# Layer-0 projection bias added as a three-row bf16 product, with the split prepared in the constants stage and the weight-load counts adjusted

A Trainium2 kernel in raw Bass, reviewed for correctness before it was run.

## The reference

~~~python
import numpy as np
import jax
import jax.numpy as jnp
def _softmax(x, axis=-1):
    return jax.nn.softmax(x, axis=axis)
def _gelu(x):
    return jax.nn.gelu(x, approximate=True)
def _silu(x):
    return jax.nn.silu(x)
def _sigmoid(x):
    return jax.nn.sigmoid(x)
def _layernorm(x, axis=-1, eps=1e-05):
    m = jnp.mean(x, axis=axis, keepdims=True)
    v = jnp.var(x, axis=axis, keepdims=True)
    return (x - m) / jnp.sqrt(v + eps)
def _scatter_add(tgt, idx, src, axis=0):
    return tgt.at[idx].add(src)
def _segment_sum(src, seg, n):
    return jax.ops.segment_sum(src, seg, n)
kernel_name = 'mk_gnn_preln_d4_gnn_r16_d17c29'
def setup_inputs(seed: int=0):
    np.random.seed(seed)
    _w = jnp.asarray
    def _rec_inputs():
        import jax
        import jax.numpy as jnp
        _gk = jax.random.key(seed)
        x = -0.0003713 + 1 * jax.random.normal(jax.random.fold_in(_gk, 1), (6250, 256), jnp.float32)
        _s = jax.random.randint(jax.random.fold_in(_gk, 2), (50000,), 0, 6250, jnp.int32)
        _d = jax.random.randint(jax.random.fold_in(_gk, 3), (50000,), 0, 6250, jnp.int32)
        _loop = jnp.arange(6250, dtype=jnp.int32)
        src = jnp.concatenate([_s, _d, _loop])
        dst = jnp.concatenate([_d, _s, _loop])
        _o = jnp.argsort(dst, stable=True)
        src = src[_o]
        dst = dst[_o]
        edge_type_8 = jax.random.randint(jax.random.fold_in(_gk, 13), (106250,), 0, 8, jnp.int32)
        return (x, src, dst, edge_type_8)
    x, src, dst, edge_type_8 = _rec_inputs()
    def _L0_gnn_setup():
        import jax, jax.numpy as jnp
        import numpy as np
        N_NODES = 3125
        N_EDGES = 50000
        DIM = 256
        HEADS = 8
        DIM_OUT = 32
        key = jax.random.key(seed)
        ks = jax.random.split(key, 9)
        s = 1.0 / np.sqrt(DIM)
        inner = HEADS * DIM_OUT
        return {'x': jax.random.normal(ks[0], (N_NODES, DIM), dtype=jnp.float32), 'Wq': jax.random.uniform(ks[1], (DIM, inner), jnp.float32, -s, s), 'bq': jax.random.uniform(ks[2], (inner,), jnp.float32, -s, s), 'Wk': jax.random.uniform(ks[3], (DIM, inner), jnp.float32, -s, s), 'bk': jax.random.uniform(ks[4], (inner,), jnp.float32, -s, s), 'Wv': jax.random.uniform(ks[5], (DIM, inner), jnp.float32, -s, s), 'bv': jax.random.uniform(ks[6], (inner,), jnp.float32, -s, s), 'src': jax.random.randint(ks[7], (N_EDGES,), 0, N_NODES), 'dst': jax.random.randint(ks[8], (N_EDGES,), 0, N_NODES)}
    _L0_gnn_all = _L0_gnn_setup()
    _L0_gnn_in = {k: v for k, v in _L0_gnn_all.items() if k in ('Wq', 'bq', 'Wk', 'bk', 'Wv', 'bv')}
    del _L0_gnn_all
    def _L1_gnn_setup():
        import jax, jax.numpy as jnp
        import numpy as np
        N = 3125
        DIM = 256
        E = 50000
        def _srgnn_conv(x, W, b, src, dst, num_nodes):
            xl = x @ W.T + b
            msgs = xl[src]
            agg = jax.ops.segment_sum(msgs, dst, num_segments=num_nodes)
            cnt = jax.ops.segment_sum(jnp.ones((src.shape[0],), x.dtype), dst, num_segments=num_nodes)
            return agg / jnp.maximum(cnt, 1.0)[:, None]
        key = jax.random.key(seed)
        ks = jax.random.split(key, 11)
        stdv = 1.0 / np.sqrt(DIM)
        u = lambda k, shape: jax.random.uniform(k, shape, jnp.float32, -stdv, stdv)
        hidden = jax.random.normal(ks[0], (N, DIM), jnp.float32)
        edge_index = jax.random.randint(ks[1], (2, E), 0, N, jnp.int64)
        return {'hidden': hidden, 'edge_index': edge_index, 'W_in': u(ks[2], (DIM, DIM)), 'b_in': u(ks[3], (DIM,)), 'W_out': u(ks[4], (DIM, DIM)), 'b_out': u(ks[5], (DIM,)), 'W_ih': u(ks[6], (3 * DIM, 2 * DIM)), 'b_ih': u(ks[7], (3 * DIM,)), 'W_hh': u(ks[8], (3 * DIM, DIM)), 'b_hh': u(ks[9], (3 * DIM,))}
    _L1_gnn_all = _L1_gnn_setup()
    _L1_gnn_in = {k: v for k, v in _L1_gnn_all.items() if k in ('W_in', 'b_in', 'W_out', 'b_out', 'W_ih', 'b_ih', 'W_hh', 'b_hh')}
    del _L1_gnn_all
    def _L2_gnn_setup():
        import jax, jax.numpy as jnp
        import numpy as np
        N = 3125
        E = 50000
        DIN = 256
        DOUT = 256
        R = 8
        key = jax.random.key(seed)
        k1, k2, k3, k4, k5, k6 = jax.random.split(key, 6)
        h = jax.random.normal(k1, (N, DIN), dtype=jnp.float32)
        weight = jax.random.normal(k2, (R, DIN, DOUT), dtype=jnp.float32) * (1.0 / np.sqrt(DIN))
        sl_w = jax.random.normal(k3, (DOUT, DIN), dtype=jnp.float32) * (1.0 / np.sqrt(DIN))
        sl_b = jax.random.normal(k4, (DOUT,), dtype=jnp.float32) * 0.01
        edge_index = jax.random.randint(k5, (2, E), 0, N, dtype=jnp.int32)
        edge_type = jax.random.randint(k6, (E,), 0, R, dtype=jnp.int32)
        return {'h': h, 'weight': weight, 'sl_w': sl_w, 'sl_b': sl_b, 'edge_index': edge_index, 'edge_type': edge_type, 'num_nodes': N}
    _L2_gnn_all = _L2_gnn_setup()
    _L2_gnn_in = {k: v for k, v in _L2_gnn_all.items() if k in ('weight', 'sl_w', 'sl_b')}
    del _L2_gnn_all
    def _L3_gnn_setup():
        import jax, jax.numpy as jnp
        import numpy as np
        N_NODES = 6250
        N_EDGES = 100000
        D_IN = 256
        HEADS = 8
        D_HEAD = 32
        NEG_SLOPE = 0.2
        BN_EPS = 1e-05
        key = jax.random.key(seed)
        ks = jax.random.split(key, 8)
        x = jax.random.normal(ks[0], (N_NODES, D_IN), dtype=jnp.float32)
        edge_index = jax.random.randint(ks[1], (2, N_EDGES), 0, N_NODES, dtype=jnp.int32)
        W = jax.random.normal(ks[2], (D_IN, HEADS * D_HEAD), dtype=jnp.float32) / np.sqrt(D_IN)
        att_src = jax.random.normal(ks[3], (HEADS, D_HEAD), dtype=jnp.float32) / np.sqrt(D_HEAD)
        att_dst = jax.random.normal(ks[4], (HEADS, D_HEAD), dtype=jnp.float32) / np.sqrt(D_HEAD)
        bias = jax.random.normal(ks[5], (HEADS * D_HEAD,), dtype=jnp.float32) * 0.01
        gamma = jnp.ones((HEADS * D_HEAD,), dtype=jnp.float32)
        beta = jnp.zeros((HEADS * D_HEAD,), dtype=jnp.float32)
        return {'x': x, 'edge_index': edge_index, 'W': W, 'att_src': att_src, 'att_dst': att_dst, 'bias': bias, 'gamma': gamma, 'beta': beta}
    _L3_gnn_all = _L3_gnn_setup()
    _L3_gnn_in = {k: v for k, v in _L3_gnn_all.items() if k in ('W', 'att_src', 'att_dst', 'bias', 'gamma', 'beta')}
    del _L3_gnn_all
    return {'x': x, 'src': src, 'dst': dst, 'edge_type_8': edge_type_8, 'L0_gnn_Wq': _L0_gnn_in['Wq'], 'L0_gnn_bq': _L0_gnn_in['bq'], 'L0_gnn_Wk': _L0_gnn_in['Wk'], 'L0_gnn_bk': _L0_gnn_in['bk'], 'L0_gnn_Wv': _L0_gnn_in['Wv'], 'L0_gnn_bv': _L0_gnn_in['bv'], 'L1_gnn_W_in': _L1_gnn_in['W_in'], 'L1_gnn_b_in': _L1_gnn_in['b_in'], 'L1_gnn_W_out': _L1_gnn_in['W_out'], 'L1_gnn_b_out': _L1_gnn_in['b_out'], 'L1_gnn_W_ih': _L1_gnn_in['W_ih'], 'L1_gnn_b_ih': _L1_gnn_in['b_ih'], 'L1_gnn_W_hh': _L1_gnn_in['W_hh'], 'L1_gnn_b_hh': _L1_gnn_in['b_hh'], 'L2_gnn_weight': _L2_gnn_in['weight'], 'L2_gnn_sl_w': _L2_gnn_in['sl_w'], 'L2_gnn_sl_b': _L2_gnn_in['sl_b'], 'L3_gnn_W': _L3_gnn_in['W'], 'L3_gnn_att_src': _L3_gnn_in['att_src'], 'L3_gnn_att_dst': _L3_gnn_in['att_dst'], 'L3_gnn_bias': _L3_gnn_in['bias'], 'L3_gnn_gamma': _L3_gnn_in['gamma'], 'L3_gnn_beta': _L3_gnn_in['beta']}
def reference(x, src, dst, edge_type_8, L0_gnn_Wq, L0_gnn_bq, L0_gnn_Wk, L0_gnn_bk, L0_gnn_Wv, L0_gnn_bv, L1_gnn_W_in, L1_gnn_b_in, L1_gnn_W_out, L1_gnn_b_out, L1_gnn_W_ih, L1_gnn_b_ih, L1_gnn_W_hh, L1_gnn_b_hh, L2_gnn_weight, L2_gnn_sl_w, L2_gnn_sl_b, L3_gnn_W, L3_gnn_att_src, L3_gnn_att_dst, L3_gnn_bias, L3_gnn_gamma, L3_gnn_beta):
    import jax
    import jax.numpy as jnp
    def _L0_gnn_ref(x, Wq, bq, Wk, bk, Wv, bv, src, dst):
        import jax, jax.numpy as jnp
        import numpy as np
        N_NODES = 3125
        N_EDGES = 50000
        DIM = 256
        HEADS = 8
        DIM_OUT = 32
        n = x.shape[0]
        q = (x @ Wq + bq).reshape(n, HEADS, DIM_OUT)
        k = (x @ Wk + bk).reshape(n, HEADS, DIM_OUT)
        v = (x @ Wv + bv).reshape(n, HEADS, DIM_OUT)
        scores = jnp.einsum('ehd,ehd->eh', q[src], k[dst]) / jnp.sqrt(jnp.asarray(DIM_OUT, dtype=x.dtype))
        m = jax.ops.segment_max(scores, dst, num_segments=n)
        m = jnp.where(jnp.isfinite(m), m, 0.0)
        e = jnp.exp(scores - m[dst])
        z = jax.ops.segment_sum(e, dst, num_segments=n)
        p = e / jnp.maximum(z[dst], 1e-16)
        out = jax.ops.segment_sum(v[src] * p[:, :, None], dst, num_segments=n)
        return out.reshape(n, HEADS * DIM_OUT)
    def _L1_gnn_ref(hidden, edge_index, W_in, b_in, W_out, b_out, W_ih, b_ih, W_hh, b_hh):
        import jax, jax.numpy as jnp
        import numpy as np
        N = 3125
        DIM = 256
        E = 50000
        def _srgnn_conv(x, W, b, src, dst, num_nodes):
            xl = x @ W.T + b
            msgs = xl[src]
            agg = jax.ops.segment_sum(msgs, dst, num_segments=num_nodes)
            cnt = jax.ops.segment_sum(jnp.ones((src.shape[0],), x.dtype), dst, num_segments=num_nodes)
            return agg / jnp.maximum(cnt, 1.0)[:, None]
        src, dst = (edge_index[0], edge_index[1])
        n = hidden.shape[0]
        input_in = _srgnn_conv(hidden, W_in, b_in, src, dst, n)
        input_out = _srgnn_conv(hidden, W_out, b_out, dst, src, n)
        inputs = jnp.concatenate([input_in, input_out], axis=-1)
        gi = inputs @ W_ih.T + b_ih
        gh = hidden @ W_hh.T + b_hh
        i_r, i_i, i_n = jnp.split(gi, 3, axis=-1)
        h_r, h_i, h_n = jnp.split(gh, 3, axis=-1)
        reset_gate = jax.nn.sigmoid(i_r + h_r)
        input_gate = jax.nn.sigmoid(i_i + h_i)
        new_gate = jnp.tanh(i_n + reset_gate * h_n)
        return (1.0 - input_gate) * hidden + input_gate * new_gate
    def _L2_gnn_ref(h, weight, sl_w, sl_b, edge_index, edge_type, num_nodes):
        import jax, jax.numpy as jnp
        import numpy as np
        N = 3125
        E = 50000
        DIN = 256
        DOUT = 256
        R = 8
        src, dst = (edge_index[0], edge_index[1])
        hW = jnp.einsum('nd,rde->rne', h, weight)
        msg = hW[edge_type, src]
        m = jax.ops.segment_sum(msg, dst, num_segments=num_nodes)
        deg = jax.ops.segment_sum(jnp.ones_like(dst, dtype=h.dtype), dst, num_segments=num_nodes)
        deg = jnp.maximum(deg, 1.0)[:, None]
        return h @ sl_w.T + sl_b + m / deg
    def _L3_gnn_ref(x, edge_index, W, att_src, att_dst, bias, gamma, beta):
        import jax, jax.numpy as jnp
        import numpy as np
        N_NODES = 6250
        N_EDGES = 100000
        D_IN = 256
        HEADS = 8
        D_HEAD = 32
        NEG_SLOPE = 0.2
        BN_EPS = 1e-05
        N = x.shape[0]
        H, D = att_src.shape
        xh = (x @ W).reshape(N, H, D)
        a_src = jnp.einsum('nhd,hd->nh', xh, att_src)
        a_dst = jnp.einsum('nhd,hd->nh', xh, att_dst)
        loops = jnp.arange(N, dtype=edge_index.dtype)
        src = jnp.concatenate([edge_index[0], loops])
        dst = jnp.concatenate([edge_index[1], loops])
        e = jax.nn.leaky_relu(a_src[src] + a_dst[dst], NEG_SLOPE)
        m = jax.ops.segment_max(e, dst, num_segments=N)
        e = jnp.exp(e - m[dst])
        denom = jax.ops.segment_sum(e, dst, num_segments=N)
        alpha = e / denom[dst]
        msg = xh[src] * alpha[:, :, None]
        out = jax.ops.segment_sum(msg, dst, num_segments=N).reshape(N, H * D) + bias
        mean = jnp.mean(out, axis=0)
        var = jnp.var(out, axis=0)
        out = (out - mean) * jax.lax.rsqrt(var + BN_EPS) * gamma + beta
        return out + x
    edge_index = jnp.stack([src, dst])
    h = jnp.maximum(_layernorm(x, axis=-1), 0.0)
    x = x + _L0_gnn_ref(h, L0_gnn_Wq, L0_gnn_bq, L0_gnn_Wk, L0_gnn_bk, L0_gnn_Wv, L0_gnn_bv, src, dst)
    h = jnp.maximum(_layernorm(x, axis=-1), 0.0)
    x = x + _L1_gnn_ref(h, edge_index, L1_gnn_W_in, L1_gnn_b_in, L1_gnn_W_out, L1_gnn_b_out, L1_gnn_W_ih, L1_gnn_b_ih, L1_gnn_W_hh, L1_gnn_b_hh)
    h = jnp.maximum(_layernorm(x, axis=-1), 0.0)
    x = x + _L2_gnn_ref(h, L2_gnn_weight, L2_gnn_sl_w, L2_gnn_sl_b, edge_index, edge_type_8, 6250)
    h = jnp.maximum(_layernorm(x, axis=-1), 0.0)
    x = x + _L3_gnn_ref(h, edge_index, L3_gnn_W, L3_gnn_att_src, L3_gnn_att_dst, L3_gnn_bias, L3_gnn_gamma, L3_gnn_beta)
    return x
_drawn_inputs = setup_inputs
def setup_inputs(seed=0):
    import zlib
    import numpy as np
    out = dict(_drawn_inputs(seed))
    spreads = {'L3_gnn_gamma': (1.0, 0.2), 'L3_gnn_beta': (0.0, 0.1)}
    factors = {'L0_gnn_Wq': 4.43,
     'L0_gnn_bq': 8.0,
     'L0_gnn_Wk': 4.563,
     'L0_gnn_bk': 8.0,
     'L1_gnn_b_in': 8.0,
     'L1_gnn_b_out': 7.361,
     'L1_gnn_b_ih': 4.593,
     'L1_gnn_b_hh': 6.729,
     'L2_gnn_sl_b': 8.0,
     'L3_gnn_bias': 8.0}
    for name, (base, spread) in spreads.items():
        noise = np.random.default_rng([zlib.crc32(name.encode()), seed]).standard_normal(out[name].shape)
        drawn = base * np.exp(spread * noise) if base else spread * noise
        out[name] = jnp.asarray(drawn.astype(out[name].dtype))
    for name, factor in factors.items():
        out[name] = (out[name] * factor).astype(out[name].dtype)
    return out
~~~

## The kernel before

This version passed the check below.

Parts that the change does not touch are left out, as marked.

~~~python
from contextlib import ExitStack
import numpy as np
import concourse.bass as bass
from concourse import mybir
F32, I32, U8, BF16 = mybir.dt.float32, mybir.dt.int32, mybir.dt.uint8, mybir.dt.bfloat16
ALU, ACT, AX = mybir.AluOpType, mybir.ActivationFunctionType, mybir.AxisListType
DVE = mybir.EngineType.DVE
PE = mybir.EngineType.PE
P = 128
N, D, HEADS, DH, RELS, EDGES = 6250, 256, 8, 32, 8, 106250
TILES = 50
NP = TILES * P
COLS = 16 * -(-EDGES // (16 * P))
SLOTS = 880
GROUP = 8
RING = 16
ITERS = SLOTS // RING
ACCW = D + HEADS
KHW = D + 1
ROW = 2 * D + HEADS
BIG = 2.0 ** 126
HW = DH + 1
MIDS = 4 * D
# ... lines 24 to 49 left out
def build(nc, ctx, a, out):
    def sb(name, shape, dt=F32):
        return ctx.enter_context(nc.sbuf_tensor(name, shape, dt))
    def sem(name):
        return ctx.enter_context(nc.semaphore(name))
    def dram(name, shape, dt=F32):
        return nc.dram_tensor(name, shape, dt).ap()
# ... lines 57 to 74 left out
    kh3 = kh[:, :].rearrange("p (t f) -> p t f", f=KHW)
    rows = sb("rows", [P, RING, ROW])
    oh = sb("oh", [P, 2, GROUP, P])
    oht = sb("oht", [P, 2, GROUP, P])
    mnode = sb("mnode", [P, TILES * HEADS])
    m3 = mnode[:, :].rearrange("p (t h) -> p t h", h=HEADS)
    bcast = kh[:, 1024:1024 + 5 * D]
    adst_at = 6400
    adst = kh[:, adst_at:adst_at + TILES * HEADS]
    adst_parts = kh[:, adst_at:adst_at + 3 * TILES * HEADS].rearrange("p (k t h) -> p k t h", k=3, h=HEADS)
    own = kh[:, 2560:2560 + TILES * HEADS]
    own3 = own.rearrange("p (t h) -> p t h", h=HEADS)
    adst3 = adst.rearrange("p (t h) -> p t h", h=HEADS)
    src_i = sb("src_i", [P, SLOTS], I32)
    rel_i = sb("rel_i", [P, SLOTS], I32)
    dl = sb("dl", [P, SLOTS])
    last = sb("last", [P, SLOTS])
    new_tile = sb("new_tile", [P, SLOTS], U8)
    shared = sb("shared", [P, SLOTS // GROUP * P], U8)
    starts = shared[0:HEADS * GROUP, :].rearrange("p (g e) -> p g e", e=P)
    tile_i = shared[64:65, 0:4 * SLOTS].bitcast(I32)
    out_tile_i = shared[64:65, 4 * SLOTS:8 * SLOTS].bitcast(I32)
    wts = sb("wts", [P, 22 * D])
    brow = oht[0:1, :, :, :].rearrange("p h g e -> p (h g e)")
    ident, iota_row = sb("ident", [P, P]), sb("iota_row", [P, P])
    ones = sb("ones", [P, P])
    rdeg = sb("rdeg", [P, TILES])
    small = sb("small", [P, 64])
    psum = ctx.enter_context(nc.psum_tensor("psum", [P, 8, 512], F32))
    stage = sem("stage")
    ring = [sem(f"ring{b}") for b in range(RING)]
    def landed(use):
        return 16 * (use + 2)
    waits = {e: sem(f"waits_{e}") for e in ("dve",)}
    def waited(eng, name):
        eng.sem_inc(waits[name], 1)
    def now(i, p, n=2):
        return n * i + p + n + 1
    def prev(i, p, n=2):
        return n * i + p + 1
    progs = {k: [] for k in ("sync", "gpsimd", "vector", "scalar", "tensor")}
    def stage_of(**parts):
        for k in progs:
            progs[k].append(parts.get(k))
    weights_sem = sem("weights")
    weights = [0]
    KEYS, EROWS = 1024, P * COLS // 1024
    FIRST_K, LAST_K = 10, 17
    TILE_BIT, NODE_BIT = 24, 16
# ... lines 124 to 130 left out
    MASKS = 4
    mask = [kh[0:EROWS, 8 * KEYS + k * KEYS // 2:8 * KEYS + (k + 1) * KEYS // 2].bitcast(BF16) for k in range(MASKS)]
    PROWS = P - EROWS
    PBLK = KEYS // P
    pads = kh_i[0:PROWS, 10 * KEYS:11 * KEYS].rearrange("r (b j) -> r b j", j=P)
    idle = kh[0:PROWS, 11 * KEYS:12 * KEYS].rearrange("r (b j) -> r b j", j=P)
    idle_i = kh_i[0:PROWS, 7 * KEYS:8 * KEYS].rearrange("r (b j) -> r b j", j=P)
    tcount = wts[:, 0:PROWS * PBLK]
    tile1_pad = wts[0:PROWS, 256:256 + PBLK]
    tile1_pad_i = small[0:PROWS, 16:16 + PBLK].bitcast(I32)
    n_i, rest_i, pad_i = (wts[0:PROWS, 288 + 16 * k:288 + 16 * k + PBLK].bitcast(I32) for k in range(3))
    pad_f = wts[0:PROWS, 336:336 + PBLK]
    part_f = wts[:, 352:353]
    part_i = wts[:, 353:354].bitcast(I32)
    PHASES = LAST_K - FIRST_K
    bit_i = wts[:, 360:360 + PHASES + 1].bitcast(I32)
    turn_i = wts[:, 376:376 + PHASES].bitcast(I32)
    turn_f = small[:, 0:PHASES]
    sign0 = small[:, 8:9]
    CONSTS = 8
    one_b = small[:, 10:11].bitcast(BF16)[:, 0:1]
    loaded = sem("loaded")
    consts = sem("consts")
    v_own = Chain(sem("v_own"))
    mask_ready, mask_used = sem("mask_ready"), sem("mask_used")
    cnt_ready, pads_ps, pads_ready, pads_in = sem("cnt_ready"), sem("pads_ps"), sem("pads_ready"), sem("pads_in")
    cols_ready, cols_turned, upper_kept = sem("cols_ready"), sem("cols_turned"), sem("upper_kept")
    def const_sync(sp):
        for to, name in ((u_dst, "dst"), (u_src, "src"), (u_typ, "typ")):
            sp.dma_start(to, a[name].rearrange("p c -> (p c)").rearrange("(r k) -> r k", k=KEYS)).then_inc(loaded, 16)
        sp.wait_ge(pads_ready, 1)
        sp.dma_start(keys_i[0][EROWS:P, :], pads.rearrange("r b j -> r (b j)")).then_inc(pads_in, 16)
        sp.wait_ge(pads_in, 16)
    def const_gpsimd(pool):
        g = nc.gpsimd
        for b in range(RING):
            pool.dma_start(oh[:, 0, b, 0:8] if b < GROUP else oh[:, 1, b - GROUP, 0:8],
                           a["x"][0:P, 0:8]).then_inc(ring[b], 16)
        imprecise = dict(allow_small_or_imprecise_dtypes=True)
        g.iota(iota_row[:, :], [[1, P]], base=0, channel_multiplier=0, **imprecise).then_inc(consts, 1)
        g.iota(part_f, [[1, 1]], base=0, channel_multiplier=1, **imprecise).then_inc(consts, 1)
        g.iota(tile1_pad, [[1, PBLK]], base=1, channel_multiplier=PBLK, **imprecise).then_inc(consts, 1)
        g.memset(one_b, 1.0).then_inc(consts, 1)
        g.memset(tcount, 0.0).then_inc(consts, 1)
        g.memset(ones[:, :], 1.0).then_inc(consts, 1)
        g.memset(ident[:, :], 0.0).then_inc(consts, 1)
        pool.wait_ge(consts, CONSTS - 1)
        g.affine_select(out=ident[:, :], in_=ident[:, :], compare_op=ALU.not_equal, fill=1.0,
                        base=0, pattern=[[-1, P]], channel_multiplier=1).then_inc(consts, 1)
        for b in range(RING):
            pool.wait_ge(ring[b], landed(-1))
        clear_sums(pool)
    def blocks(ap, d):
        return ap.rearrange("p (n w d) -> p n w d", w=2, d=d)
    def merge(c, to, of, d, flip=False, hi=None):
        v = nc.vector
        lo, hi = blocks(of, d)[:, :, 0], blocks(of, d)[:, :, 1] if hi is None else hi
        to_lo, to_hi = blocks(to, d)[:, :, 0], blocks(to, d)[:, :, 1]
        c.step(v.tensor_tensor(to_lo, lo, hi[:, :, ::-1] if flip else hi, ALU.min))
        c.then(v.tensor_tensor(to_hi, hi, lo[:, :, ::-1] if flip else lo, ALU.max))
    def ps_cols(half):
        return psum[:, 2 * half:2 * half + 2, :].rearrange("p b c -> p (b c)")
    def upper(half, d):
        return kh[:, 9 * KEYS + half * KEYS // 2:9 * KEYS + (half + 1) * KEYS // 2].rearrange("p (n d) -> p n d", d=d)
    def const_vector(dve):
        v, c = nc.vector, v_own.bind(dve)
        dve.wait_ge(loaded, 48)
        c.then(v.tensor_scalar(tile1_i, u_dst, float(P), None, ALU.add))
        c.then(v.tensor_scalar(tile1_i, tile1_i, 7, None, ALU.logical_shift_right))
        c.then(v.tensor_scalar(tile1_b, tile1_i, 1.0, None, ALU.mult))
        for t in range(TILES - 1):
# ... lines 202 to 209 left out
        dve.wait_ge(consts, CONSTS)
        c.step(v.tensor_copy(part_i, part_f))
        c.then(v.tensor_scalar(tile1_pad, tile1_pad, 63.0, None, ALU.min))
        c.step(v.tensor_copy(tile1_pad_i, tile1_pad))
        for m in range(PHASES):
# ... lines 215 to 226 left out
        c.then(v.tensor_copy(pad_f, pad_i))
        c.then(v.tensor_tensor(idle, iota_row[0:PROWS, :].unsqueeze(1).to_broadcast([PROWS, PBLK, P]),
                               pad_f.unsqueeze(2).to_broadcast([PROWS, PBLK, P]), ALU.is_ge))
        c.step(v.tensor_scalar(idle_i, idle, 63.0, None, ALU.mult))
        c.then(v.tensor_copy(pads, tile1_pad_i.unsqueeze(2).to_broadcast([PROWS, PBLK, P])))
# ... lines 232 to 265 left out
    SORTED = (sum(range(1, FIRST_K + 1)) + sum(range(FIRST_K + 1, LAST_K + 1)) + PHASES) % 2
# ... lines 267 to 290 left out
    GROUPS = SLOTS // GROUP
# ... lines 292 to 298 left out
    def clear_sums(pool):
        nc.gpsimd.memset(acc[:, :], 0.0).then_inc(sums_clear, 1)
    flags_set = sem("flags_set")
    flags_out = sem("flags_out")
# ... lines 303 to 348 left out
    TI = TILES // 2
# ... lines 350 to 369 left out
    def tile_loop(eng, lo, step, count=None):
        def both(i, final=False):
            step(i, 0, i, 1)
            step(i, 1, None if final else i + 1, 0)
# ... lines 374 to 377 left out
        if count:
            v_own.leave(TI - 1)
        both(lo + TI - 1, True)
    def stream(sp, lo, table, outputs, used):
        def load(i, p):
# ... lines 383 to 390 left out
        with sp.Fori(lo, lo + TI - 1) as i:
            for p in range(2):
                step(i, p, True)
        for p in range(2):
            step(lo + TI - 1, p, False)
    def stats_of(dve, c, i, p, x):
        c.then(nc.vector.bn_stats(stats[p], x[p]))
# ... lines 398 to 403 left out
    def normalise(dve, c, i, p, x):
        dve.wait_ge(std_ready, now(i, p))
        c.then(nc.vector.reciprocal(rsd[p], sd[p]))
        nc.vector.tensor_scalar(nb[p], x[p], mv[p][:, 0:1], rsd[p], ALU.subtract,
                                ALU.mult).then_inc(norm_ready, 1)
    def turn(pe, i, p):
        pe.wait_ge(norm_ready, now(i, p))
        for k in range(2):
            mm = nc.tensor.transpose(psum[:, p, k * P:(k + 1) * P], nb[p][:, k * P:(k + 1) * P], ident[:, :])
        mm.then_inc(turn_ps, 1)
    def turned_relu(act, ip, p):
        act.wait_ge(turn_ps, now(ip, p))
        nc.scalar.activation(ht[p], psum[:, p, 0:D], ACT.Relu).then_inc(ht_ready, 1)
    def project(to, p, w, width, at, size, bias=None):
        for k in range(2):
            mm = nc.tensor.matmul(to, ht[p][:, k * P:(k + 1) * P], w[:, k * width + at:k * width + at + size],
                                  start=k == 0, stop=bias is None and k == 1)
        if bias is not None:
            mm = nc.tensor.matmul(to, ones[0:1, :], bias, start=False, stop=True)
        return mm
    def load_weights(sp, *pairs):
        for to, of in pairs:
            sp.dma_start(to, of).then_inc(weights_sem, 16)
    def kmajor(w, k):
        return w.rearrange("(k p) n -> p k n", p=P)
    W0 = 3 * D
    qv = carve(ROW)
    qv_ps = sem("qv_ps")
    scale_q = 1.0 / float(np.sqrt(DH))
    def l0_sync(sp):
        load_weights(sp, (wts[:, 0:2 * W0].rearrange("p (k n) -> p k n", k=2), kmajor(a["w0"], 2)),
                     (brow[:, 0:W0], a["b0"]))
        def outputs(i, p):
            sp.wait_ge(a_ready, now(i, p))
            sp.dma_start(tile_rows(qv_tab, 2 * i + p), qv[p]).then_inc(out_a[p], 16)
        def store_hots(first, to):
            for g in range(first, to):
                sp.wait_ge(hot_made, g + 1)
                sp.dma_start(hots[g * P:(g + 1) * P, :], hot_buf[g % HOTS]).then_inc(hots_out[g % HOTS], 16)
        def load(i, p):
            sp.wait_ge(b_ready, prev(i, p))
            sp.dma_start(xb[p], tile_rows(a["x"], 2 * i + p)).then_inc(x_in[p], 16)
        stored = 0
        load(0, 0)
        load(0, 1)
        for i in range(TI):
            for p in range(2):
                if i + 1 < TI:
                    load(i + 1, p)
                upto = (2 * i + p) * GROUPS // TILES
# ... lines 454 to 461 left out
    def l0_vector(dve):
# ... lines 463 to 471 left out
        def hot(g):
            if g >= HOTS:
                dve.wait_ge(hots_out[g % HOTS], 16 * (g // HOTS))
            nc.vector.tensor_tensor(
                hot_buf[g % HOTS].rearrange("p (g e) -> p g e", e=P),
                iota_row[:, :].unsqueeze(1).to_broadcast([P, GROUP, P]),
                dl[:, g * GROUP:(g + 1) * GROUP].unsqueeze(2).to_broadcast([P, GROUP, P]),
                ALU.is_equal).then_inc(hot_made, 1)
        prepare(0, 0)
# ... lines 481 to 489 left out
    def l0_scalar(act):
# ... lines 491 to 495 left out
                prepare(ni, np_)
            act.wait_ge(qv_ps, now(i, p))
            act.wait_ge(out_a[p], 16 * (i + 1))
            nc.scalar.mul(qv[p][:, 0:D], psum[:, 2 + p, 0:D], scale_q)
            nc.scalar.copy(heads_of(qv[p][:, D:]), by_head(psum[:, 2 + p, D:2 * D])).then_inc(a_ready, 1)
        for p in range(2):
            nc.scalar.copy(ends_of(qv[p][:, D:]), ones[:, 0:HEADS])
        prepare(0, 0)
        tile_loop(act, 0, step)
    def l0_tensor(pe):
        def step(i, p, ni, np_):
            pe.wait_ge(ht_ready, now(i, p))
            pe.wait_ge(a_ready, prev(i, p))
            project(psum[:, 2 + p, :], p, wts, W0, 0, 2 * D, brow[:, 0:2 * D]).then_inc(qv_ps, 1)
            if ni is not None:
                turn(pe, ni, np_)
            pe.wait_ge(dve_evac, prev(i, p))
            project(psum[:, 4 + p, 0:D], p, wts, W0, 2 * D, D, brow[:, 2 * D:3 * D]).then_inc(proj_ps, 1)
        pe.wait_ge(weights_sem, 32)
        turn(pe, 0, 0)
        tile_loop(pe, 0, step)
    HOTS = 6
    hot_made, hots_out = sem("hot_made"), [sem(f"hots_out{b}") for b in range(HOTS)]
    oht_flat = oht[:, :, :, :].rearrange("p h g e -> p (h g e)")
    hot_at = [oh[:, b // 2, 4 * (b % 2):4 * (b % 2) + 4].rearrange("p g e -> p (g e)") for b in range(4)]
    hot_buf = [ap.bitcast(BF16) for ap in (*hot_at, oht_flat[:, W0:W0 + 512], oht_flat[:, W0 + 512:W0 + 1024])]
    stage_of(sync=l0_sync, vector=l0_vector, scalar=l0_scalar, tensor=l0_tensor)
    oh_ready, agg_done, acc_done = sem("oh_ready"), sem("agg_done"), sem("acc_done")
    def gather(pool, j, b, table, width, index, together=1):
        if b % together == 0:
            pool.wait_ge(agg_done, prev(j, b + together - 1, RING))
        nc.gpsimd.indirect_dma_start(rows[:, b, 0:width], None, table,
                                     bass.IndirectOffsetOnAxis(index, 0)).then_inc(ring[b], 16)
    def slot_tiles(engine, s0, count=RING, of=tile_i):
        _, tiles = nc.values_load_multi_w_load_instructions(
            of[0:1, bass.ds(s0, count)], engines=[engine], min_val=0, max_val=TILES - 1,
            skip_runtime_bounds_check_because="a minimum with TILES - 1 made them")
        return tiles
    def one_hots(dve, j, s0, h, to=oh, local=dl):
        if to is oh:
            dve.wait_ge(agg_done, prev(j, h * GROUP + GROUP - 1, RING))
        nc.vector.tensor_tensor(
            to[:, h], iota_row[:, :].unsqueeze(1).to_broadcast([P, GROUP, P]),
            local[:, bass.ds(s0 + h * GROUP, GROUP)].unsqueeze(2).to_broadcast([P, GROUP, P]),
            ALU.is_equal).then_inc(oh_ready, 1)
    def aggregate(pe, j, b, at, width, banks=(6, 7)):
        pe.wait_ge(acc_done, now(j, b - len(banks), RING))
        nc.tensor.matmul(psum[:, banks[b % len(banks)], 0:width], oh[:, b // GROUP, b % GROUP],
                         rows[:, b, at:at + width], start=True, stop=True).then_inc(agg_done, 1)
    def accumulate(dve, j, b, tile, width, banks=(6, 7), sums=acc3):
        dve.wait_ge(agg_done, now(j, b, RING))
        dve.wait_ge(acc_done, now(j, b - 1, RING))
        to = sums[:, bass.ds(tile, 1), 0:width].rearrange("p a f -> p (a f)")
        nc.vector.tensor_tensor(to, to, psum[:, banks[b % len(banks)], 0:width], ALU.add).then_inc(acc_done, 1)
    oht_ps, oht_sb, oht16_sb, wide_ready = sem("oht_ps"), sem("oht_sb"), sem("oht16_sb"), sem("wide_ready")
    key_ps, pair_used = sem("key_ps"), sem("pair_used")
# ... lines 552 to 565 left out
    GH = GROUP * HEADS
    score = att_place(GH)
    shift = att_place(GH)
    BESTW, TOPW = GROUP * (HEADS + 1), 9 * HEADS
# ... lines 570 to 617 left out
    def attention(k, ka, dot, table, width, vat):
# ... lines 619 to 750 left out
        def keep_turned(act, j, h):
# ... lines 752 to 754 left out
            if dot:
                act.wait_ge(key_ps, prev(i, 4 * h + 3, 8))
                nc.scalar.copy(oht[:, h].rearrange("p g e -> p (g e)"), ps_turn).then_inc(oht_sb, 1)
            nc.scalar.copy(oht16[:, h].rearrange("p g e -> p (g e)"), ps_turn).then_inc(oht16_sb, 1)
        def source_scores(act, j, h):
# ... lines 760 to 842 left out
        def scan_scores(dve, j, h):
            i = j - shift_j
            dve.wait_ge(score_ps, now(i, h))
            dve.wait_ge(seg_ready, now(i, h))
            nc.vector.tensor_tensor_scan(run[h], seg[h], ps_score, -BIG, ALU.add, ALU.max).then_inc(scan_ready, 1)
        def take_best(dve, c, j, h):
            dve.wait_ge(back_ps, now(j - shift_j, h))
# ... lines 850 to 854 left out
        def update_maxima(dve, c, j, h, between=lambda: None):
# ... lines 856 to 876 left out
            c.then(v.tensor_tensor_scan(top[h][:, ::-1], mark[h][:, 1:9 * HEADS + 1][:, ::-1], ahead[h][:, ::-1],
                                        -BIG, ALU.add, ALU.max))
            v.tensor_tensor(mold[h], h9(found[h])[:, :, 0], h9(top[h])[:, :, 0], ALU.subtract).then_inc(fall_ready, 1)
            split(c, v, [both3[h][:, 2 * k * TOPW:(2 * k + 1) * TOPW] for k in range(3)], TOPW).then_inc(max_ready, 1)
        def shift_scores(dve, c, j, h):
# ... lines 882 to 884 left out
            if dot:
                c.then(v.tensor_reduce(sh(peak[h]), ps_max.rearrange("p s k h -> p s h k"), axis=AX.X, op=ALU.add))
                v.tensor_tensor(sh(shift[h]), own_score, sh(peak[h]), ALU.subtract).then_inc(shifted, 1)
                return
            part = edge_both[h].rearrange("p (s b h) -> p s b h", b=2, h=HEADS)
            c.then(v.tensor_reduce(part, ps_both.rearrange("p s k b h -> p s b h k"), axis=AX.X, op=ALU.add))
            c.then(v.tensor_tensor(sh(edge_sum[h]), own_score, part[:, :, 1], ALU.add))
            c.then(v.scalar_tensor_tensor(edge_sum[h], edge_sum[h], 0.2, edge_sum[h], ALU.mult, ALU.max))
            v.tensor_tensor(sh(shift[h]), sh(edge_sum[h]), part[:, :, 0], ALU.subtract).then_inc(shifted, 1)
        def lower_sums(dve, c, j, h, tile):
            dve.wait_ge(alpha_ready, now(j - shift_j, h))
# ... lines 896 to 1018 left out
    def norm_steps(dve, c, x, stages):
# ... lines 1020 to 1031 left out
        def normal(t, n):
            p = t % 2
            c.wait(n)
            v.tensor_scalar(nb[p], x[t % 4], mv[p][:, 0:1], rsd[p], ALU.subtract, ALU.mult).then_inc(norm_ready, 1)
        return spread, gather_stats, variance, inverse, normal
    def l0e_sync(sp):
# ... lines 1038 to 1108 left out
    def l0e_gpsimd(pool):
        g = nc.gpsimd
        b1 = a["b1"]
        pool.dma_start(raw_ih, kmajor(a["w_ih"], 4)).then_inc(fold_in, 16)
        for w, name in enumerate(("w_in", "w_out")):
            pool.dma_start(raw_w[w].rearrange("p (k n) -> p k n", k=2), kmajor(a[name], 2)).then_inc(fold_in, 16)
        for k in range(4):
            pool.dma_start(bias_col[:, k:k + 1], b1[:, k * P:(k + 1) * P].rearrange("a p -> p a")).then_inc(fold_in, 16)
        pool.dma_start(w_hh, kmajor(a["w_hh"], 2)).then_inc(fold_in, 16)
        pool.dma_start(bias_row[:, 0:W3D], b1[:, 2 * D:5 * D]).then_inc(fold_in, 16)
        pool.dma_start(bias_row[:, W3D:4 * D], b1[:, 7 * D:8 * D]).then_inc(fold_in, 16)
# ... lines 1120 to 1125 left out
        for k in range(3):
            pool.wait_ge(part_made, 2 + 2 * k)
            g.tensor_copy(bias_part[k], bias_row).then_inc(part_made, 1)
            if k < 2:
                pool.wait_ge(part_made, 3 + 2 * k)
                g.tensor_tensor(bias_row, bias_row, bias_part[k], ALU.subtract).then_inc(part_made, 1)
        pool.wait_ge(part_made, 7)
        for k in range(3):
# ... lines 1134 to 1306 left out
    EACH = SLOTS // TILES
# ... lines 1308 to 1312 left out
    def l1_sync(sp):
        for to, name in ((u_src, "src"), (u_dst, "dst")):
            sp.dma_start(to, a[name].rearrange("p c -> (p c)").rearrange("(r k) -> r k", k=KEYS)).then_inc(ends_in, 16)
        sp.wait_ge(pads_ready, 2)
        sp.dma_start(keys_i[0][EROWS:P, :], pads.rearrange("r b j -> r (b j)")).then_inc(pads_in, 16)
# ... lines 1318 to 1342 left out
    def l1_vector(dve):
        v, c = nc.vector, v_own.bind(dve)
        def halve(t, phase):
# ... lines 1346 to 1356 left out
            if phase == 2:
                c.wait()
                v.tensor_scalar(g_gin[:, p], total[:, 0:D], rdeg[:, t:t + 1], None, ALU.mult).then_inc(half_ready, 1)
        v.memset(rows[:, :, D:KHW], 1.0).then_inc(ones_set, 1)
        c.step(v.memset(marks6, 1.0))
        one_hots(dve, K1, 0, 0)
# ... lines 1363 to 1395 left out
    def l1_tensor(pe):
        t = nc.tensor
        def gates_of(k, phase):
# ... lines 1399 to 1407 left out
            elif phase == 5:
                for b in range(2):
                    t.transpose(psum[:, 0, D + b * P:D + (b + 1) * P], g_h[:, p, b * P:(b + 1) * P], ident[:, :])
                t.matmul(psum[0:6, 1, 0:P], marks6[:, p], ident[:, :], start=True, stop=True).then_inc(half_ps, 1)
            elif 8 <= phase < 12:
                if phase == 8:
# ... lines 1414 to 1423 left out
            elif phase == 14:
                t.matmul(psum[:, 3, D:], turned[2], weight[2][:, 2 * D:], start=True, stop=False)
                t.matmul(psum[:, 3, D:], turned[3], weight[3][:, 2 * D:], start=False, stop=False)
                t.matmul(psum[:, 3, D:], marks_row[p], gb_in[:, 3 * D:], start=False, stop=True).then_inc(part_ps, 1)
            else:
                return False
# ... lines 1430 to 1476 left out
    CHUNKS = [(0, 512), (512, 512), (1024, 512), (1536, 512), (2048, 256)]
    ON_ACT = 3
# ... lines 1479 to 1502 left out
            if t + 2 < TILES:
                load(t + 2)
            sp.wait_ge(chunk_act, ON_ACT * (t + 1))
            sp.wait_ge(a_ready, now(i, p))
            sp.dma_start(hw_tab[t * P * RELS:(t + 1) * P * RELS, :].rearrange("(n r) f -> n (r f)", r=RELS),
                         hwb[p]).then_inc(out_a[p], 16)
            sp.wait_ge(b_ready, now(i, p))
            sp.dma_start(tile_rows(xs_tab, t), xsb[p]).then_inc(out_b[p], 16)
        for p in range(2):
            sp.wait_ge(out_a[p], 16 * (2 * TI + 1))
            sp.wait_ge(out_b[p], 16 * (2 * TI + 1))
    def mix_gpsimd(pool):
        g = nc.gpsimd
        def base(t):
            i, p = at_tile(t)
            pool.wait_ge(old_in[p], 16 * (t // 2 + 1))
            pool.wait_ge(x_in[p], 16 * (i + 2))
            g.tensor_tensor(gx[p], gx[p], gh[p], ALU.add).then_inc(base_ready, 1)
        pool.wait_ge(weights_sem, 32 + 32)
        base(0)
        for t in range(TILES):
            i, p = at_tile(t)
            if t + 1 < TILES:
                base(t + 1)
            pool.wait_ge(base_ready, t + 1)
            pool.wait_ge(step_ready, t + 1)
            g.tensor_tensor(gx[p], gx[p], gcand[p], ALU.add).then_inc(x2_ready, 1)
            pool.wait_ge(x2_ready, t + 1)
            pool.wait_ge(out_b[p], 16 * (i - TI + 1))
            g.tensor_tensor(xsb[p], gx[p], b2_rows, ALU.add).then_inc(xs_ready, 1)
    def mix_vector(dve):
        v, c = nc.vector, v_own.bind(dve)
        def prepare(t):
            p, other = t % 2, kh3[:, t:t + 1, :].rearrange("p a f -> p (a f)")
            if t >= 2:
                dve.wait_ge(gt_ps, t - 1)
            c.step(v.tensor_scalar_min(marks3[p], other[:, D:KHW].to_broadcast([P, 3]), 1.0))
            c.then(v.tensor_scalar_max(cmax[p], other[:, D:KHW], 1.0))
            c.then(v.reciprocal(cinv[p], cmax[p]))
            v.tensor_scalar(gout[p], other[:, 0:D], cinv[p], None, ALU.mult).then_inc(pre_ready, 1)
        def unit(t):
# ... lines 1544 to 1556 left out
            dve.wait_ge(old_in[p], 16 * (t // 2 + 1))
            c.then(v.tensor_tensor(gcand[p], gcand[p], gh[p], ALU.subtract))
            v.tensor_tensor(gcand[p], gcand[p], gpre[p][:, D:], ALU.mult).then_inc(step_ready, 1)
            dve.wait_ge(x2_ready, t + 1)
# ... lines 1561 to 1607 left out
    def mix_tensor(pe):
        t_ = nc.tensor
        def turn_out(t):
# ... lines 1611 to 1617 left out
            for k in range(2):
                t_.transpose(ps_out[:, k * P:(k + 1) * P], gout[p][:, k * P:(k + 1) * P], ident[:, :])
            t_.matmul(ps_marks, marks3[p], ident[:, :], start=True, stop=True).then_inc(gt_ps, 1)
        def gates(t, to, at, size, freed):
            p = t % 2
            pe.wait_ge(gt_sb, t + 1)
            if t >= 1:
                pe.wait_ge(freed, t)
            for k in range(2):
                t_.matmul(to, gturned[p][:, k * P:(k + 1) * P], folded[:, 2 + k, at:at + size],
                          start=k == 0, stop=False)
            t_.matmul(to, marks3_row[p], gb_out[:, at:at + size], start=False, stop=True).then_inc(gate_ps, 1)
        def turn_norm(t):
            i, p = at_tile(t)
            pe.wait_ge(norm_ready, now(i, p))
            pe.wait_ge(gt_sb, min(t + 2, TILES))
            for k in range(2):
                mm = t_.transpose(ps_norm[:, k * P:(k + 1) * P], nb[p][:, k * P:(k + 1) * P], ident[:, :])
            mm.then_inc(turn_ps, 1)
        turn_out(0)
        gates(0, ps_gate, 0, 2 * D, gate_sum)
        gates(0, ps_new, 2 * D, D, new_sum)
        turn_out(1)
        pe.wait_ge(weights_sem, 32 + 32)
        for t in range(TILES):
            i, p = at_tile(t)
            if t + 1 < TILES:
                gates(t + 1, ps_gate, 0, 2 * D, gate_sum)
            turn_norm(t)
            if t + 1 < TILES:
                gates(t + 1, ps_new, 2 * D, D, new_sum)
            if t + 2 < TILES:
                turn_out(t + 2)
            pe.wait_ge(ht_ready, now(i - TI, p))
            for k, (at, size) in enumerate(CHUNKS):
                if t >= 1:
                    if k < ON_ACT:
                        pe.wait_ge(chunk_act, ON_ACT * (t - 1) + k + 1)
                    elif k == ON_ACT:
                        pe.wait_ge(a_ready, now(*at_tile(t - 1)))
                    else:
                        pe.wait_ge(b_ready, now(*at_tile(t - 1)))
                project(psum[:, 3 + k, 0:size], p, w2_rows, W2, at, size).then_inc(chunk_ps, 1)
    stage_of(sync=mix_sync, gpsimd=mix_gpsimd, vector=mix_vector, scalar=mix_scalar, tensor=mix_tensor)
    K2 = 3 * ITERS
    W3 = D + 2 * HEADS
    w3_rows = wts[:, 0:2 * W3]
    w3_wide = w3_rows.rearrange("p (k n) -> p k n", k=2)
    att_both = bcast[:, 0:2 * D].rearrange("p (a f) -> p a f", a=2)
    folding = [wts[:, 2 * W3 + k * 2 * D:2 * W3 + (k + 1) * 2 * D].rearrange("p (a f) -> p a f", a=2) for k in range(2)]
    def l2_sync(sp):
        load_weights(sp, (w3_wide[:, :, 0:D], kmajor(a["w3"], 2)))
        sp.dma_start(bcast, a["rows3"].to_broadcast([P, 5 * D])).then_inc(att_in, 16)
    def l2_gpsimd(pool):
        for n in range(SLOTS):
            gather(pool, K2 + n // RING, n % RING, hw_tab, D, rel_i[:, n:n + 1], together=4)
    def l2_vector(dve):
        c = v_own.bind(dve)
        one_hots(dve, K2, 0, 0)
        one_hots(dve, K2, 0, 1)
        c.then(nc.vector.memset(acc[:, :], 0.0))
        c.step(nc.vector.memset(mnode[:, :], -BIG))
        def fold_scores(k):
            w = w3_wide[:, k, 0:D].unsqueeze(1).to_broadcast([P, 2, D])
            c.then(nc.vector.tensor_tensor(folding[k], w, att_both, ALU.mult))
            c.step(nc.vector.tensor_reduce(w3_wide[:, k, D:].rearrange("p (a h) -> p a h", a=2),
                                           folding[k].rearrange("p a (h d) -> p a h d", d=DH), axis=AX.X, op=ALU.add))
        for n in range(SLOTS):
            j, b = K2 + n // RING, n % RING
            if b == 0:
                tiles = slot_tiles(DVE, n)
            accumulate(dve, j, b, tiles[b], D)
            if n == 2 * RING + 4:
                dve.wait_ge(att_in, 16)
                dve.wait_ge(weights_sem, 32 + 32 + 16)
                fold_scores(0)
            if n == 2 * RING + 12:
                fold_scores(1)
            after = n + GROUP
            if n % GROUP == 2 and n > GROUP and after < SLOTS:
                one_hots(dve, K2 + after // RING, after // RING * RING, after % RING // GROUP)
        dve.wait_ge(acc_done, now(K2 + ITERS - 1, RING - 1, RING))
    def l2_tensor(pe):
        for n in range(SLOTS):
            j, b = K2 + n // RING, n % RING
            if n % GROUP == 0:
                pe.wait_ge(oh_ready, 2 * (j - K1) + b // GROUP + 1)
            pe.wait_ge(ring[b], landed(j))
            aggregate(pe, j, b, 0, D)
            keep_warm(psum[:, 0, :], 1)
    stage_of(sync=l2_sync, gpsimd=l2_gpsimd, vector=l2_vector, tensor=l2_tensor)
    place[0] = common_end
    xs4, x3b, xr = ([row for _ in range(2) for row in carve(n)] for n in (D, D, ACCW))
# ... lines 1711 to 1740 left out
    def l3_vector(dve):
# ... lines 1742 to 1749 left out
        def residual(t):
            i, p = at_tile(t, 3)
            dve.wait_ge(norm_ready, now(i, p))
            v.scalar_tensor_tensor(x3b[t % 4], nb[p], 0.0, x3b[t % 4], ALU.max, ALU.add).then_inc(a_ready, 1)
        sums(0)
        dve.wait_ge(x_used, 1)
# ... lines 1756 to 1771 left out
        c.then(v.tensor_tensor(own3, pairs[:, :, 0], pairs[:, :, 1], ALU.add))
        c.step(v.scalar_tensor_tensor(own, own, 0.2, own, ALU.mult, ALU.max))
        parts = [kh[:, adst_at + k * TILES * HEADS:adst_at + (k + 1) * TILES * HEADS] for k in range(3)]
        c.then(split(c, v, parts, TILES * HEADS))
    def l3_scalar(act):
        def evacuate(t):
            i, p = at_tile(t, 3)
            act.wait_ge(proj_ps, now(i - 2 * TI, p))
            if t >= 4:
                act.wait_ge(xh_out[t % 4], xh_stored(t - 4))
            nc.scalar.copy(heads_of(xr[t % 4]), by_head(psum[:, 2 + p, 0:D]))
            nc.scalar.copy(ends_of(xr[t % 4]), psum[:, 2 + p, D:D + HEADS])
            nc.scalar.copy(pairs[:, t], psum[:, 2 + p, D:D + 2 * HEADS].rearrange(
                "p (a h) -> p a h", h=HEADS)).then_inc(act_evac, 1)
        root(act, *at_tile(0, 3))
        for t in range(TILES):
            i, p = at_tile(t, 3)
            if t + 1 < TILES:
                root(act, *at_tile(t + 1, 3))
            turned_relu(act, i - TI, p)
            if t >= 1:
                evacuate(t - 1)
        evacuate(TILES - 1)
    def l3_tensor(pe):
        pe.wait_ge(weights_sem, 32 + 32 + 16)
        turn(pe, *at_tile(0, 3))
        for t in range(TILES):
            i, p = at_tile(t, 3)
            if t + 1 < TILES:
                turn(pe, *at_tile(t + 1, 3))
            pe.wait_ge(ht_ready, now(i - TI, p))
            pe.wait_ge(act_evac, prev(t // 2, p))
            project(psum[:, 2 + p, 0:W3], p, w3_rows, W3, 0, W3).then_inc(proj_ps, 1)
    stage_of(sync=l3_sync, vector=l3_vector, scalar=l3_scalar, tensor=l3_tensor)
    attention(4, 1, False, xh_tab, ACCW, 0)
    bias_b, gamma_b, beta_b = bcast[:, 2 * D:3 * D], bcast[:, 3 * D:4 * D], bcast[:, 4 * D:5 * D]
    FULL, REST = N // P, N % P
    NT, FXH, FX, SQ = FULL + 1, 4, 4, 4
    fxh = [flat[:, k * ACCW:(k + 1) * ACCW] for k in range(FXH)]
    fx = [flat[:, 1280 + k * D:1280 + (k + 1) * D] for k in range(FX)]
    sq = [flat[:, 3072 + k * D:3072 + (k + 1) * D] for k in range(SQ)]
    first_b = flat[:, 4352:4352 + D]
    by_edges, by_own, top_f = (kh[:, 4096 + k * TILES * HEADS:4096 + (k + 1) * TILES * HEADS] for k in range(3))
# ... lines 1815 to 1822 left out
    def of_tile(factor, t):
        n = count_of(t)
        return t8(factor)[0:n, t:t + 1, :].rearrange("p a f -> p (a f)").unsqueeze(2).to_broadcast([n, HEADS, DH])
    es_ready, wself_ready = sem("es_ready"), sem("wself_ready")
    shift_b, mean_b, gain_b, lift_b = (kh[:, k * D:(k + 1) * D] for k in range(4))
# ... lines 1828 to 1838 left out
    def final_vector(dve):
# ... lines 1840 to 1861 left out
        LEAD = 4
# ... lines 1863 to 1884 left out
        c.then(v.scalar_tensor_tensor(shift_b, psum[:, 1, 0:D], 1.0 / N, shift_b, ALU.mult, ALU.subtract))
        v.tensor_scalar(shift_b, shift_b, 0.0, 1e-5, ALU.max, ALU.add).then_inc(var_sb, 1)
        dve.wait_ge(gain_ready, 1)
        c.then(v.reciprocal(gain_b, gain_b))
# ... lines 1889 to 1904 left out
    def final_tensor(pe):
        t_ = nc.tensor
        pe.wait_ge(first_ready, 1)
        t_.matmul(psum[:, 2, 0:D], ones[:, :], first_b, start=True, stop=True).then_inc(first_ps, 1)
        for t in range(NT):
            n = count_of(t)
# ... lines 1911 to 1998 left out
UPTO = None
def kernel(**inputs):
# ... lines 2001 to 2023 left out
    args = {k[3:]: nc.dram_tensor(k, v.shape, mybir.dt.from_np(v.dtype), kind="ExternalInput").ap()
            for k, v in arrays.items()}
    out = nc.dram_tensor("out", (N, D), F32, kind="ExternalOutput").ap()
# ... lines 2027 to 2030 left out
~~~

## The change

The layer-0 q/k/v projection added its bias with a one-row fp32 matmul. The change splits the bias into three bf16 terms (high, middle, low) on three partitions and adds it with one K=3 bf16 matmul against a row block of bf16 ones, which is cheaper on the tensor engine and keeps fp32 accuracy. GpSimd makes the split once, at the end of the constants stage, from a broadcast load of `b0`. The bias no longer passes through `load_weights`, so every later threshold on `weights_sem` drops by 16.

~~~diff
--- before.py
+++ after.py
@@ -94,9 +94,8 @@
     starts = shared[0:HEADS * GROUP, :].rearrange("p (g e) -> p g e", e=P)
     tile_i = shared[64:65, 0:4 * SLOTS].bitcast(I32)
     out_tile_i = shared[64:65, 4 * SLOTS:8 * SLOTS].bitcast(I32)
     wts = sb("wts", [P, 22 * D])
-    brow = oht[0:1, :, :, :].rearrange("p h g e -> p (h g e)")
     ident, iota_row = sb("ident", [P, P]), sb("iota_row", [P, P])
     ones = sb("ones", [P, P])
     rdeg = sb("rdeg", [P, TILES])
     small = sb("small", [P, 64])
@@ -154,11 +153,19 @@
     v_own = Chain(sem("v_own"))
     mask_ready, mask_used = sem("mask_ready"), sem("mask_used")
     cnt_ready, pads_ps, pads_ready, pads_in = sem("cnt_ready"), sem("pads_ps"), sem("pads_ready"), sem("pads_in")
     cols_ready, cols_turned, upper_kept = sem("cols_ready"), sem("cols_turned"), sem("upper_kept")
+    W0 = 3 * D
+    place0 = rows[0:3, :, :].rearrange("p r w -> p (r w)")
+    bias_rest, bias_cut = place0[:, 0:W0], place0[:, W0:W0 + W0 // 2].bitcast(BF16)
+    brow = oht[0:3, :, :, :].rearrange("p h g e -> p (h g e)")[:, 0:W0 // 2].bitcast(BF16)
+    ones16 = oht[0:3, :, :, :].rearrange("p h g e -> p (h g e)")[:, W0 // 2:W0 // 2 + P // 2].bitcast(BF16)
+    below = small[0:3, 42:44]
+    bias_in, bias_split = sem("bias_in"), sem("bias_split")
     def const_sync(sp):
         for to, name in ((u_dst, "dst"), (u_src, "src"), (u_typ, "typ")):
             sp.dma_start(to, a[name].rearrange("p c -> (p c)").rearrange("(r k) -> r k", k=KEYS)).then_inc(loaded, 16)
+        sp.dma_start(bias_rest, a["b0"].to_broadcast([3, W0])).then_inc(bias_in, 16)
         sp.wait_ge(pads_ready, 1)
         sp.dma_start(keys_i[0][EROWS:P, :], pads.rearrange("r b j -> r (b j)")).then_inc(pads_in, 16)
         sp.wait_ge(pads_in, 16)
     def const_gpsimd(pool):
@@ -179,8 +186,24 @@
                         base=0, pattern=[[-1, P]], channel_multiplier=1).then_inc(consts, 1)
         for b in range(RING):
             pool.wait_ge(ring[b], landed(-1))
         clear_sums(pool)
+        split_bias(pool)
+    def split_bias(pool):
+        g = nc.gpsimd
+        pool.wait_ge(bias_in, 16)
+        g.memset(ones16, 1.0).then_inc(bias_split, 1)
+        g.tensor_scalar(below[:, 0:1], part_f[0:3], 1.0, None, ALU.min).then_inc(bias_split, 1)
+        g.tensor_scalar(below[:, 1:2], part_f[0:3], -1.0, 0.0, ALU.add, ALU.max).then_inc(bias_split, 1)
+        for k in range(2):
+            g.tensor_copy(bias_cut, bias_rest).then_inc(bias_split, 1)
+            pool.wait_ge(bias_split, 3 * k + 4)
+            g.tensor_scalar(bias_cut, bias_cut, below[:, k:k + 1], None, ALU.mult).then_inc(bias_split, 1)
+            pool.wait_ge(bias_split, 3 * k + 5)
+            g.tensor_tensor(bias_rest, bias_rest, bias_cut, ALU.subtract).then_inc(bias_split, 1)
+            pool.wait_ge(bias_split, 3 * k + 6)
+        g.tensor_copy(brow, bias_rest).then_inc(bias_split, 1)
+        pool.wait_ge(bias_split, 10)
     def blocks(ap, d):
         return ap.rearrange("p (n w d) -> p n w d", w=2, d=d)
     def merge(c, to, of, d, flip=False, hi=None):
         v = nc.vector
@@ -418,22 +441,20 @@
         for k in range(2):
             mm = nc.tensor.matmul(to, ht[p][:, k * P:(k + 1) * P], w[:, k * width + at:k * width + at + size],
                                   start=k == 0, stop=bias is None and k == 1)
         if bias is not None:
-            mm = nc.tensor.matmul(to, ones[0:1, :], bias, start=False, stop=True)
+            mm = nc.tensor.matmul(to, ones16, bias, start=False, stop=True)
         return mm
     def load_weights(sp, *pairs):
         for to, of in pairs:
             sp.dma_start(to, of).then_inc(weights_sem, 16)
     def kmajor(w, k):
         return w.rearrange("(k p) n -> p k n", p=P)
-    W0 = 3 * D
     qv = carve(ROW)
     qv_ps = sem("qv_ps")
     scale_q = 1.0 / float(np.sqrt(DH))
     def l0_sync(sp):
-        load_weights(sp, (wts[:, 0:2 * W0].rearrange("p (k n) -> p k n", k=2), kmajor(a["w0"], 2)),
-                     (brow[:, 0:W0], a["b0"]))
+        load_weights(sp, (wts[:, 0:2 * W0].rearrange("p (k n) -> p k n", k=2), kmajor(a["w0"], 2)))
         def outputs(i, p):
             sp.wait_ge(a_ready, now(i, p))
             sp.dma_start(tile_rows(qv_tab, 2 * i + p), qv[p]).then_inc(out_a[p], 16)
         def store_hots(first, to):
@@ -510,9 +531,9 @@
             if ni is not None:
                 turn(pe, ni, np_)
             pe.wait_ge(dve_evac, prev(i, p))
             project(psum[:, 4 + p, 0:D], p, wts, W0, 2 * D, D, brow[:, 2 * D:3 * D]).then_inc(proj_ps, 1)
-        pe.wait_ge(weights_sem, 32)
+        pe.wait_ge(weights_sem, 16)
         turn(pe, 0, 0)
         tile_loop(pe, 0, step)
     HOTS = 6
     hot_made, hots_out = sem("hot_made"), [sem(f"hots_out{b}") for b in range(HOTS)]
@@ -1517,9 +1538,9 @@
             i, p = at_tile(t)
             pool.wait_ge(old_in[p], 16 * (t // 2 + 1))
             pool.wait_ge(x_in[p], 16 * (i + 2))
             g.tensor_tensor(gx[p], gx[p], gh[p], ALU.add).then_inc(base_ready, 1)
-        pool.wait_ge(weights_sem, 32 + 32)
+        pool.wait_ge(weights_sem, 16 + 32)
         base(0)
         for t in range(TILES):
             i, p = at_tile(t)
             if t + 1 < TILES:
@@ -1637,9 +1658,9 @@
         turn_out(0)
         gates(0, ps_gate, 0, 2 * D, gate_sum)
         gates(0, ps_new, 2 * D, D, new_sum)
         turn_out(1)
-        pe.wait_ge(weights_sem, 32 + 32)
+        pe.wait_ge(weights_sem, 16 + 32)
         for t in range(TILES):
             i, p = at_tile(t)
             if t + 1 < TILES:
                 gates(t + 1, ps_gate, 0, 2 * D, gate_sum)
@@ -1688,9 +1709,9 @@
                 tiles = slot_tiles(DVE, n)
             accumulate(dve, j, b, tiles[b], D)
             if n == 2 * RING + 4:
                 dve.wait_ge(att_in, 16)
-                dve.wait_ge(weights_sem, 32 + 32 + 16)
+                dve.wait_ge(weights_sem, 16 + 32 + 16)
                 fold_scores(0)
             if n == 2 * RING + 12:
                 fold_scores(1)
             after = n + GROUP
@@ -1792,9 +1813,9 @@
             if t >= 1:
                 evacuate(t - 1)
         evacuate(TILES - 1)
     def l3_tensor(pe):
-        pe.wait_ge(weights_sem, 32 + 32 + 16)
+        pe.wait_ge(weights_sem, 16 + 32 + 16)
         turn(pe, *at_tile(0, 3))
         for t in range(TILES):
             i, p = at_tile(t, 3)
             if t + 1 < TILES:
~~~

## The check

The check is the build for the chip, then a run in the instruction-level simulator with its race detector on. The run must end, and the outputs must be finite and agree with the reference within bounds. The ways it can end:

A. it passes
B. a data race: two accesses to the same memory (SBUF, PSUM or DRAM) that nothing orders, a PSUM bank conflict among them
C. a semaphore race: a wait that different increments can meet, or an increment or clear that is not ordered with a wait and can change what the wait sees
D. deadlock or hang: instructions wait on each other for ever, whether the build finds the cycle, the simulator stops, or the run times out
E. NaN or inf turns up in an output or on the way
F. wrong values: finite, but they differ from the reference by more than the check allows
G. a read of memory that was never written or still holds another tile's data, or an access out of bounds
H. the build refuses the kernel: no space, an operand or instruction that the hardware rules do not allow, or a check of the builder such as low-precision accumulation
I. the chip stops the program with an error

## The review, before the run

**The split itself.** All three rows start as b.
- `below[:, 0]` is min(p, 1), which is 0, 1, 1. `below[:, 1]` is max(p−1, 0), which is 0, 0, 1.
- Trip k=0 subtracts bf16(b) on rows 1 and 2. Trip k=1 subtracts the next bf16 term on row 2 only.
- `g.tensor_copy(brow, bias_rest)` then leaves hi, mid and lo on rows 0, 1 and 2. Scaling by 0 or 1 is exact, and so are the residual subtractions. The three terms restore about 24 bits, so numerics are safe.

**Counts on `bias_split`.** The memset and two `tensor_scalar` give 3.
- Trip 0 reaches 4, 5, 6 against waits of 4, 5, 6. Trip 1 reaches 7, 8, 9 against 7, 8, 9. The last copy makes 10 against `pool.wait_ge(bias_split, 10)`.
- Every GpSimd read after a GpSimd write has a wait between. The wait for 4 also covers `below`. Only Pool increments this semaphore.

**`bias_in`.** One DMA gives 16, and Pool waits for 16. The DMA is issued before `sp.wait_ge(pads_ready, 1)`, so it depends on nothing that could form a cycle.

**`part_f`.** Pool's iota writes it, and `pool.wait_ge(consts, CONSTS - 1)` (7 of 7 earlier increments) precedes the new reads. The visible vector code only reads it. `tcount` is `wts[:, 0:192]` and the pad scratch lies at 256 to 343, so neither covers word 352.

**Layout.** `brow` takes words 0–383 of `oht` and holds 768 bf16. `ones16` takes 384–447 and holds 128 bf16.
- The two hot buffers in `oht` start at `W0` = 768, so they do not reach the bias. The other four are in `oh`.
- `bias_rest` and `bias_cut` are words 0–767 and 768–1151 of `rows`, which has 8320 per partition.
- Every word read is written first.

**Const stage to layer 0.** PE now reads data that Pool wrote in an earlier stage, and none of its local waits is on `bias_split`. Order therefore rests on the stage boundary.
- Existing code already needs that boundary: `l0_sync` overwrites the `wts` scratch of the constants stage without a local wait.
- Pool drains its split before leaving the stage.

**`weights_sem`.** Layer 0 loads one transfer (16). The visible mix thresholds, on GpSimd and PE, imply two more transfers, making 48. `l2_sync` loads one, making 64. The five visible waits are 16, 16+32 twice and 16+32+16 twice. They agree, each equals the full total at its point, and no early increment can satisfy one. A missed 64 in hidden mix code would stall, but all visible sites were changed.

**The matmul.** `ones16` [3,128] and `brow[:, 0:2 * D]` [3,512] are both bf16 and start at partition 0. The output is 512 fp32, exactly one bank.
- `start=False, stop=True` closes the group as before, and banks and waits are unchanged.
- The Trainium skill's PSUM page says accumulation follows the written bits and the flags; the input dtype of each matmul in the group plays no part.
- The mix stage's `marks3_row` against `gb_out` has the same K=3 shape.
- Only the two layer-0 calls of `project` are seen to pass a bias, so hard-wiring `ones16` is safe there.

**Builder rules.** `b0` was already loaded into a [1, W0] slice, and `rows3` shows the same `to_broadcast` DMA idiom. GpSimd touches only SBUF. A bf16 copy followed by a subtract already runs on GpSimd for `bias_part`.

**Least trusted place.** `brow` and `ones16` must now survive in `oht` from the constants stage until layer 0, whereas before `brow` was loaded at its start. A hidden stage between them using `oht` as scratch would corrupt the bias. A hidden constants-stage use of `rows` or of `small[:, 42:44]` would be a race. The visible sort scratch is all in `kh`, `wts` and low columns of `small`, the dummy ring loads go to `oh`, and the visible carved tiles belong to later stages. Nothing visible collides.

Chances: A 0.80, B 0.05, C 0.01, D 0.03, E 0.01, F 0.04, G 0.01, H 0.04, I 0.01.

Forecast: A

## The result

The version passed the check. It also gave the right result on a Trainium2 chip.

## Which parts matter

Each of these was run through the same check:

- the change without its part at lines 161 to 183 (from `sp.wait_ge(pads_ready, 1)`) of the kernel before: read memory that it had not written, or went out of bounds ("RuntimeError: Attempt to read data for sbuf tensor oht (id: 10) accessed memory that's uninitialized")
- the change without its part at lines 1521 to 1641 (from `pool.wait_ge(weights_sem, 32 + 32)`) of the kernel before: deadlocked ("DeadlockException: Deadlock detected! / simulate(): machine quiescent with 10 timeline(s) still parked — deadlock: /   core 0 I-12456: parked on SemWait { wait: SyncWait { sync_type: semaphore, id: 118, ant_name: Some("weights"), wait_mode: sem_ge_imm, wait_value: Some(64), wait_reg: None }, receive_overhead_ns: 8 }")
- the change without its part at lines 1692 to 1796 (from `dve.wait_ge(weights_sem, 32 + 32 + 16)`) of the kernel before: deadlocked ("DeadlockException: Deadlock detected! / simulate(): machine quiescent with 13 timeline(s) still parked — deadlock: /   core 0 I-13078: parked on SemWait { wait: SyncWait { sync_type: semaphore, id: 165, ant_name: Some("agg_done"), wait_mode: sem_ge_imm, wait_value: Some(2696), wait_reg: None }, receive_overhead_ns: 8 }")

## Why

**Who fills the bias operands.** `brow` and `ones16` lie in `oht`, and layer 0 no longer loads anything there for the bias. In the change, `g.memset(ones16, 1.0)` and `g.tensor_copy(brow, bias_rest)` write them in the constants stage. Without the part that issues the load and makes the split, the simulator stopped with "Attempt to read data for sbuf tensor oht (id: 10) accessed memory that's uninitialized". So nothing earlier writes all the bytes that are read.

**What orders the split.** Pool waits for `bias_in` at 16 before it reads `bias_rest`.
- The memset and the two `below` operations make 3. Trip 0 then reaches 4, 5 and 6; trip 1 reaches 7, 8 and 9; the last copy makes 10.
- The waits are `3 * k + 4`, `3 * k + 5`, `3 * k + 6` and finally 10, so each read follows the write it needs.
- Only Pool increments this semaphore, so a value of 4 means that `below` is complete too.

A wait inside the trips that is one too low would leave a read of `bias_cut` or `bias_rest` not ordered by the semaphore after its write (not run).

**What orders Pool against PE.** PE has no wait on `bias_split`. Before its loop it waits with `pe.wait_ge(weights_sem, 16)`, which counts only the weight load, and none of its printed waits in the loop is on a semaphore that the split increments. The order rests on the stage boundary. The pass with the race detector on shows that this order exists; how the boundary is made is not printed. Dropping the final wait was not run.

**The numbers.** The factors min(p, 1) and max(p−1, 0) on partitions 0, 1, 2 leave the first, second and third bf16 term in the three rows. Three 8-bit significands hold the 24 bits of an fp32 value, and the K=3 product with ones adds them. Keeping only one bf16 term would round the bias; whether the check would notice was not run.

**The thresholds on `weights_sem`.** Layer 0 now adds 16 and not 32, so the total is 48 in the mix stage and 64 after the load in `l2_sync`.

With the mix waits left at 64, the run deadlocked on "weights" with value 64. In code order the waits stand in the mix stage, on Pool and PE. The next load printed is in `l2_sync`, which the sync engine reaches only after `mix_sync`. `mix_sync` waits for `chunk_act` and `a_ready`, which depend on mix work that PE has not issued. The total stays at 48.

With the later waits left at 80, the message names `agg_done` at 2696, which is a consequence.
- DVE runs `accumulate` for slot 36 (`2 * RING + 4`), then parks on `weights_sem` at 80, before the accumulate of slot 37.
- PE can aggregate slot 38, which needs slot 36 accumulated, but slot 39 needs slot 37. `agg_done` therefore stops at `now(167, 6, RING)` = 2695.
- Pool's gather for slot 52 has j = 168 and b = 4, and waits for `prev(168, 7, RING)` = 2696.

The message does not name the engine; the count fits this gather, since DVE is already held at slot 36.

The runs left out whole parts, so they do not test each of the two waits in a part alone.

## On a chip

The chip has already given the right result, which also covers a bf16 matmul closing an accumulation group of the layer-0 projection. On GpSimd the three partitions used all belong to one Q7 core by the skill's GPSIMD page, and the code waits between dependent steps anyway. One chip result does not show how stable it is over many runs, and nothing shown gives the time saved.

## The review in hindsight

The review forecast the pass. The deciding steps were the `bias_split` count, 3 then 6 then 9 then 10 against each wait, and the re-addition of `weights_sem` as 16, 48 and 64 against the five visible waits. The two deadlocked runs support the second: the thresholds left 16 too high were not met in either.

Its least trusted place, the survival of `brow` and `ones16` in `oht` until layer 0, was well chosen. The run without the split shows that layer 0 depends on that early write; it does not test whether something in between could overwrite it.

One step is looser than it reads: "the input dtype of each matmul in the group plays no part" is credited to the PSUM page, which speaks of flags and written bits and is silent on mixing input dtypes. The passing runs settle it for this kernel, not that page.

## What to carry to other kernels

When a DMA is taken off a shared counting semaphore, re-add the total at every later stage and change every absolute threshold that counted it: the two runs with thresholds left 16 too high both deadlocked. The wait that a deadlock message names may be several steps from the cause; work its number back to a trip and follow the holders. When an operand's load is moved to an earlier stage, check that the new writer is really there and finishes before the reader's stage, since the reader's old wait no longer covers it.
